# A change to a kernel

A Trainium2 kernel in raw Bass. Each change is traced through the code before it is run; then its result is given, and at the end why.

## The inputs

The reference program's inputs, by name, type and shape:

~~~text
L0_attn_x: float32 [4, 1024, 256]
L0_attn_Wq: float32 [256, 256]
L0_attn_bq: float32 [256]
L0_attn_Wk: float32 [256, 256]
L0_attn_bk: float32 [256]
L0_attn_Wv: float32 [256, 256]
L0_attn_bv: float32 [256]
L0_attn_Wo: float32 [256, 256]
L0_attn_bo: float32 [256]
L0_ffn_wf: float32 [256, 256]
L0_ffn_uf: float32 [256, 256]
L0_ffn_bf: float32 [256]
L0_ffn_wi: float32 [256, 256]
L0_ffn_ui: float32 [256, 256]
L0_ffn_bi: float32 [256]
L0_ffn_wc: float32 [256, 256]
L0_ffn_uc: float32 [256, 256]
L0_ffn_bc: float32 [256]
L0_ffn_wo: float32 [256, 256]
L0_ffn_uo: float32 [256, 256]
L0_ffn_bo: float32 [256]
L0_ffn_in_c: float32 [256]
L0_c: float32 [4, 256]
L0_wmod: float32 [256, 1536]
~~~

## The kernel

This version passes the check below. Parts that the changes do not touch are left out, as marked.

~~~python
from contextlib import ExitStack
import concourse.bass as bass
from concourse import mybir
F32 = mybir.dt.float32
BF16 = mybir.dt.bfloat16
F32R = mybir.dt.float32r
ALU = mybir.AluOpType
ACT = mybir.ActivationFunctionType
AX = mybir.AxisListType
P = 128
BATCH, L, D = 4, 1024, 256
HEADS = 16
DK = D // HEADS
DT = D // P
TT = L // P
HALF = L // 2
GROUPS = HEADS // 2
KT = L // P
STEPS = GROUPS * KT
LEAD = 13
LAG = 2
BANKS = 3
TURNS = 4
RING = 4
STACK = 3 * DK
ROWS = STACK + 3
TILE = 64
# ... lines 28 to 32 left out
GATE_RING = 4
WQ, WK, WV, WO, WF, WI, WC, WX, UF, UI, UC = range(11)
BQ, BK, BF, BI, BC, C0 = range(6)
BV, BO, BH = range(3)
# ... lines 37 to 48 left out
SPLIT_WEIGHTS = 2
LIMIT_GATES = 40
def pair_of_tiles(i, steps):
    k = steps.index(i)
    return [2 * k, 2 * k + 1]
V_CHUNKS = ((0, 4), (5, 5), (6, 6), (7, 7))
# ... lines 55 to 60 stand in the diff
    POST = [("oT", range(4)), ("wo", range(4))]
    FFN = [("h2T", range(4)), ("gate", range(6)), ("pre", range(4)), ("gate", range(6, 12))]
    def __init__(self, b, base, split_base, qkv, post, plan=None):
        self.b, self.base, self.split_base, self.qkv, self.post = b, base, split_base, qkv, post
        self.by_turns = plan is not None
        self.plan = self.of_steps() if plan is None else plan
        self.order, n = {}, [0, 0]
        for _, name, k in self.plan:
            self.order[name, k] = tuple(n)
# ... lines 70 to 80 stand in the diff
        of_next = [n for n, _ in self.QKV]
        plan = []
        for i, (name, k) in zip(free[2:], dense):
            if self.qkv if name in of_next else self.post:
                plan.append((i, name, k))
        for hp in range(GROUPS):
            if self.post or hp:
                plan.append((hp * KT + 2, "norm", hp))
            if self.qkv or hp < GROUPS - 1:
                plan.append((hp * KT + 4, "maxT", hp))
        return sorted(plan)
    def place(self, n):
# ... lines 93 to 96 left out
        return (2 * BANKS, 0, BANKS + 1, BANKS + 2)[(n - BESIDE_SCORES) % (1 + BANKS)]
    def place_before(self, n):
        same = [m for m in range(n) if self.places[m] == self.places[n]]
        return self.plan[same[-1]][1:] if same else None
# ... lines 101 to 118 stand in the diff
    def read(self, name, k):
        who = name in BY_ACT
        return self.base[who] + self.order[name, k][who] + 1
    def split(self, name, k):
        return self.split_base + self.features.index((name, k)) + 1
# ... lines 124 to 127 left out
PROLOGUE = planned(("modT", [0]), ("hT", range(4)), ("qk", range(4)), ("v", range(4)), ("modT", [1]),
                   ("mod_rows", range(4)), ("qk", range(4, 8)), ("from_c0", range(GATES)), ("maxT", [GROUPS - 1]))
BESIDE_SCORES = 18
# ... lines 131 to 136 left out
def phases():
    before = Phase(-1, (0, 0), 0, True, False, PROLOGUE)
    first = Phase(0, before.end(), 4, True, False)
    start, one = first.end(), Phase(1, (0, 0), 0, True, True)
    def between(b):
        n = b - 1
        return (start[0] + n * one.size[0], start[1] + n * one.size[1]), 8 + n * len(one.features)
    def mid(b):
        return Phase(b, *between(b), True, True)
    last = Phase(BATCH - 1, *between(BATCH - 1), False, True)
    after = Phase(BATCH, last.end(), last.split_base + len(last.features), False, True, TAIL)
    return before, first, mid, last, after
def freed(m, n):
    before = 4 * STEPS - 1
    return n - (BANKS if m >= BANKS else m + 1 + (before - m % BANKS) % BANKS) + 1
def maxima_run(ph, i):
    return ph.qkv or i < STEPS - LEAD
# ... lines 154 to 156 left out
def adaln_layer(nc, x, w_all, cols_in, rows_in, cT, wmod_in, pieces, x1_spill, pre_spill, out):
    ctx = ExitStack()
    with ctx:
        def sb(name, shape, dt=F32):
            return ctx.enter_context(nc.sbuf_tensor(name, shape, dt))[:]
        def pb(name, shape, dt=F32):
            return ctx.enter_context(nc.psum_tensor(name, shape, dt))[:]
        def sem(name):
            return ctx.enter_context(nc.semaphore(name))
# ... lines 166 to 169 left out
        w_hi = sb("w_hi", [P, 11, DT, D], F32R)
        w_lo = sb("w_lo", [P, 11, DT, D], F32R)
        cols = sb("cols", [P, 6, DT])
        rows = sb("rows", [P, 3, D])
# ... lines 174 to 176 left out
        f_hi = sb("f_hi", [P, DT, L], F32R)
        f_lo = sb("f_lo", [P, DT, L], F32R)
        cell = sb("cell", [P, DT, L])
        cell_hi = sb("cell_hi", [P, DT, HALF], F32R)
        cell_lo = sb("cell_lo", [P, DT, HALF], F32R)
        cell_sum = sb("cell_sum", [P, DT, HALF])
        gates = sb("gates", [P, GATE_RING, HALF])
        whole = sb("whole", [P, 2, HALF])
        parts = sb("parts", [P, 2, PIECES, HALF], F32R)
        attn = sb("attn", [P, 2, 2, D])
        pre = attn
# ... lines 188 to 199 left out
        mod_rows = sb("mod_rows", [P, 2, BATCH, D])
# ... lines 201 to 209 left out
        silu_wide = probs.rearrange("p a h l -> p (a h l)")[:, DT * 6 * D:DT * (6 * D + BATCH * P)].rearrange(
            "p (t b n) -> p t b n", t=DT, b=BATCH)
        raw = [(WQ, WO, gates.rearrange("p n l -> p (n l)")[:, 0:3 * DT * D]),
               (WO, WX, x1.rearrange("p n d -> p (n d)")),
               (WX, UC + 1, cell.rearrange("p t l -> p (t l)"))]
        stack_raw = stack.bitcast(F32)
        pre_all = stack_raw.rearrange("p s k l -> p (s k l)").rearrange("p (t n d) -> p t n d", t=BATCH, d=D)
        last_hi, last_lo = (stack[:, RING - 1, n, :].rearrange("p (t l) -> p t l", t=DT) for n in range(2))
        pre_last = parts.rearrange("p n c t -> p (n c t)").bitcast(F32).rearrange("p (n d) -> p n d", d=D)
        uo = cell_sum[:, 0, :].rearrange("p (t d) -> p t d", t=DT)
        x1_chunk = probs.rearrange("p a h l -> p (a h l)").rearrange("p (k t n d) -> p k t n d", k=4, t=BATCH - 1, d=D)
# ... lines 221 to 227 stand in the diff
        c_in = sem("c_in")
        mod_in = sem("mod_in")
        qkv_in = sem("qkv_in")
        rest_in = sem("rest_in")
# ... lines 232 to 245 left out
        cs_tanhed = sem("cs_tanhed")
        silu_ready = sem("silu_ready")
        gate_rows = sem("gate_rows")
        mod_ready = sem("mod_ready")
        scoresT_full = sem("scoresT_full")
        exp_done = sem("exp_done")
        pv_done = sem("pv_done")
        acc_used = sem("acc_used")
        scores_full = sem("scores_full")
        scores_used = sem("scores_used")
        max_seq = sem("max_seq")
        max_split = sem("max_split")
        max_loaded = sem("max_loaded")
        full = sem("full")
# ... lines 260 to 272 left out
        split_features = sem("split_features")
        cell_rounded = sem("cell_rounded")
        cell_split = sem("cell_split")
# ... lines 276 to 293 left out
        first_summed = sem("first_summed")
        last_tanh = [sem(f"last_tanh{n}") for n in range(2)]
        last_gated = [sem(f"last_gated{n}") for n in range(2)]
        result_ready = [sem(f"result_ready{n}") for n in range(2)]
        out_done = [sem(f"out_done{n}") for n in range(2)]
        block = ctx.enter_context(nc.Block())
        before, first, mid, last, after = phases()
        def q_of(slot, h):
            return stack[TILE * h:TILE * (h + 1), slot, 0, :]
        def k_of(slot, h):
            return stack[TILE * h:TILE * (h + 1), slot, 1, :]
        def head_rows(h, r, n, slot, qk):
            return stack_raw[TILE * h + r:TILE * h + r + n, slot, qk, :]
        def v_heads(v, c, n, h0=0, nh=HEADS):
            return v[:, c:c + n, h0 * VW:(h0 + nh) * VW].rearrange("p c (h e) -> p c h e", e=VW)
        def bank(ph, name, k):
            if ph.by_turns:
# ... lines 311 to 317 stand in the diff
            return ap.rearrange("p (c e) -> p c e", c=2)
        def tokens(ap):
            return ap.rearrange("(n p) d -> p n d", p=P)
        @block.tensor
        def _(pe):
            mm = nc.tensor.matmul
            def max_scores(ph, i, n):
                hp, kt = divmod(i + LEAD, KT)
                slot = hp % RING
                m = 4 * i + n
                h, kh = S_ORDER[n]
                if (kt, n) == (0, 0):
                    pe.wait_ge(stack_in[slot], 16 * len(BLOCKS) * (2 * ph.b + hp // RING + 1))
                wait_past(pe, scores_used, freed(m, 4 * (STEPS * ph.b + LEAD) + m))
                mm(scores[m % BANKS][:, :], q_of(slot, h)[0:STACK, kt * P:(kt + 1) * P],
# ... lines 333 to 345 stand in the diff
                h, qh = T_ORDER[n]
                if (kt, n) == (0, 0):
                    pe.wait_ge(max_loaded, 32 * (GROUPS * ph.b + hp + 1))
                mm(take_turn(ph, 4 * i + n)[:, :], k_of(slot, h)[0:ROWS, kt * P:(kt + 1) * P],
                   q_of(slot, h)[0:ROWS, qh * HALF:(qh + 1) * HALF], start=True, stop=True).then_inc(scoresT_full, 1)
            def weigh_values(ph, i):
                step = STEPS * ph.b + i - LAG
                hp, kt = divmod((i - LAG) % STEPS, KT)
                pe.wait_ge(exp_done, 4 * step + 4)
                if kt == 0:
                    wait_past(pe, acc_used, GROUPS * ph.b + hp)
                    pe.wait_ge(v_in[chunk_of(hp)], 16 * (ph.b + 1))
                for h in range(2):
                    for qh in range(2):
                        j = 32 * (2 * h + qh)
                        head = 2 * hp + h
                        one = mm(acc[j:j + 32, :], v_now[:, kt, head * VW:head * VW + 32],
                                 probs[:, step % (LAG + 1), h, qh * HALF:(qh + 1) * HALF],
                                 start=(kt == 0), stop=(kt == KT - 1))
                one.then_inc(pv_done, 1)
            def project_features(dst, et, operands, begins=True, ends=True):
                for hi, lo, u in operands:
                    for dt in range(DT):
# ... lines 369 to 371 left out
                        mm(dst, w1, hi[:, dt, :], start=begin, stop=False)
                        mm(dst, w1, lo[:, dt, :], start=False, stop=False)
                        one = mm(dst, w2, hi[:, dt, :], start=False, stop=end)
                return one
            def project_tokens(dst, u, k):
                for c in range(2):
                    for dt in range(DT):
                        t = slice((2 * k + c) * P, (2 * k + c + 1) * P)
                        mm(by_token(dst)[:, c, :], f_hi[:, dt, t], w_hi[:, u, dt, :], start=(dt == 0), stop=False)
                        mm(by_token(dst)[:, c, :], f_hi[:, dt, t], w_lo[:, u, dt, :], start=False, stop=False)
# ... lines 382 to 387 stand in the diff
                    one = nc.tensor.transpose(dst[:, c * P:(c + 1) * P], src[:, 4 * th + c, dt * P:(dt + 1) * P],
                                              ident[:, :])
                return one
            def wait_read(ph, name, k):
                pe.wait_ge(act_read if name in BY_ACT else dve_read, ph.read(name, k))
            def fill(ph, name, k):
                n = [(a, c) for _, a, c in ph.plan].index((name, k))
                if (name, k) in ph.late:
                    turn = ph.late.index((name, k))
                    if turn < BANKS:
                        pe.wait_ge(scores_used, 4 * STEPS * BATCH)
                    else:
                        wait_read(ph, *ph.late[turn - BANKS])
# ... lines 401 to 407 left out
                dst = bank(ph, name, k)
# ... lines 409 to 426 left out
                elif name == "qk":
                    th = k % 2
                    pe.wait_ge(split_features, ph.split("hT", 2 * th + 1))
                    half = slice(th * HALF, (th + 1) * HALF)
                    one = project_features(dst, k // 4, [(f_hi[:, :, half], f_lo[:, :, half], WQ + k // 2 % 2)])
                elif name == "v":
                    pe.wait_ge(split_features, ph.split("hT", 2 * (k // 2) + 1))
                    one = project_tokens(dst, WV, k)
                elif name == "wo":
                    pe.wait_ge(split_features, ph.split("oT", 2 * (k // 2) + 1))
                    one = project_tokens(dst, WO, k)
                elif name == "gate":
                    th, et, gate = k // 6, k // 3 % 2, k % 3
                    pe.wait_ge(split_features, ph.split("h2T", 2 * th + 1))
                    half = slice(th * HALF, (th + 1) * HALF)
                    operands = [(f_hi[:, :, half], f_lo[:, :, half], WF + gate)]
                    state_there = (ph.b, th) == (BATCH, 0)
                    if ph.b > 1 and not state_there:
                        pe.wait_ge(cell_split, 2 * (ph.b - 2) + th + 1)
                        operands.append((cell_hi, cell_lo, UF + gate) if ph.b < BATCH else (last_hi, last_lo, UF + gate))
                    one = project_features(dst, et, operands, begins=not state_there)
                elif name == "from_c0":
                    pe.wait_ge(rest_in, 32)
                    pe.wait_ge(columns_in, 16)
                    lo, hi, src = raw[2]
# ... lines 452 to 456 left out
                elif name == "pre":
                    pe.wait_ge(split_features, ph.split("h2T", 2 * (k // 2) + 1))
# ... lines 459 to 474 left out
                elif name == "mod_rows":
                    for c in range(2):
                        for kt in range(DT):
                            col = (GA, GB)[k // 2] * D
                            one = mm(by_token(dst)[:, c, :], silu_wide[:, kt, 2 * (k % 2) + c, :],
                                     wmod[:, kt, col:col + D], start=(kt == 0), stop=(kt == DT - 1))
                one.then_inc(full, 1)
            def state_part(k):
                if k == 3:
                    pe.wait_ge(acc_used, GROUPS * BATCH)
                if k > 3:
                    wait_read(after, "wo", k - 4)
                pe.wait_ge(cell_split, 2 * (BATCH - 2) + 1)
                project_features(bank(after, "gate", k), k // 3, [(cell_hi, cell_lo, UF + k % 3)],
# ... lines 489 to 508 stand in the diff
            pe.wait_ge(mod_in, 16)
            for _, name, k in before.plan[:BESIDE_SCORES]:
                if (name, k) == ("qk", 0):
# ... lines 512 to 514 left out
                if (name, k) == ("mod_rows", 0):
                    pe.wait_ge(silu_ready, 2)
                fill(before, name, k)
            wait_read(before, "mod_rows", 3)
            for i in range(STEPS - LEAD, STEPS):
# ... lines 520 to 522 left out
                if m < len(before.plan) - 1:
                    _, name, k = before.plan[m]
# ... lines 525 to 547 left out
        def _(act):
            run = nc.scalar.activation
            def exponentials(ph, i, tiles):
                step = STEPS * ph.b + i
                wait_past(act, pv_done, step - LAG)
                for n in tiles:
                    h, qh = T_ORDER[n]
                    m = 4 * i + n
                    act.wait_ge(scoresT_full, 4 * STEPS * ph.b + m + 1)
                    run(probs[:, step % (LAG + 1), h, qh * HALF:(qh + 1) * HALF], scoresT[ph.turn(m)[0]],
                        ACT.Exp).then_inc(exp_done, 1)
# ... lines 559 to 561 left out
            def evacuate(ph, name, k):
                if name not in BY_ACT:
                    return
                act.wait_ge(full, ph.full(name, k))
                src = bank(ph, name, k)
                th, dt = divmod(k, 2)
                half = slice(th * HALF, (th + 1) * HALF)
                if name == "maxT":
                    wait_past(act, max_loaded, 32 * (GROUPS * ph.b + k + 1))
                    nc.scalar.copy(max_rows[:, :], src.bitcast(BF16)[0:6 * TT, 0:P]).then_inc(act_read, 1)
                elif name in FEATURES:
                    at = ph.split(name, k)
                    if name == "oT" and ph.b == BATCH:
                        nc.scalar.copy(f_hi[:, dt, half], src).then_inc(act_read, 1)
                        return
                    if k >= 2 or name == "oT":
                        wait_past(act, split_features, at - 2)
                    else:
                        wait_past(act, split_done, qk_before(ph, name))
                    if name == "oT":
                        nc.scalar.copy(whole[:, k % 2, :], src).then_inc(act_read, 1)
                    else:
                        t, shift, scale = (ph.b + 1, SA, CA) if name == "hT" else (ph.b - 1, SB, CB)
                        run(whole[:, k % 2, :], src, ACT.Identity, bias=modT[:, shift, dt, bass.ds(t, 1)],
                            scale=modT[:, scale, dt, bass.ds(t, 1)]).then_inc(act_read, 1)
                elif name == "qk":
                    n, which, et = k, k // 2 % 2, k // 4
                    if n >= 2:
# ... lines 590 to 596 stand in the diff
                    b0 = 2 * (k % 2)
                    nc.scalar.copy(mod_rows[:, k // 2, b0:b0 + 2, :], by_token(src)).then_inc(act_read, 1)
                elif name == "gate":
                    et, gate = k // 3 % 2, k % 3
                    if k == 0:
                        act.wait_ge(cell_ready, 2 * ph.b)
                    elif k >= GATE_RING:
                        act.wait_ge(gate_sum, 4 * (ph.b - 1) + (k - GATE_RING) // 3 + 1)
                    bias = cols[:, BF + gate, et:et + 1]
                    if ph.b == 1:
# ... lines 607 to 621 stand in the diff
            run(cs_tanh[:, :, :], cs[:, :, :], ACT.Tanh, scale=0.5).then_inc(cs_tanhed, 1)
            act.wait_ge(qkv_in, 16)
            lo, hi, src = raw[0]
            nc.scalar.copy(w_hi[:, lo:hi, :, :].rearrange("p u t d -> p (u t d)"), src).then_inc(w_rounded, 1)
            act.wait_ge(mod_seq, 1)
            act.wait_ge(biases_ready, 1)
            for _, name, k in before.plan:
                evacuate(before, name, k)
                if (name, k) == ("qk", 3):
# ... lines 631 to 633 left out
                    for block, h, qk, part in BLOCKS:
                        if qk == 0:
                            act.dma_start(head_rows(h, block * DK, DK, 0, qk),
                                          part_of[qk, part, 0, h]).then_inc(stack_in[0], 16)
# ... lines 638 to 642 left out
            for _, name, k in after.plan:
                evacuate(after, name, k)
                if (name, k) in TANH_BEHIND:
                    chunk = TANH_BEHIND.index((name, k))
                    for n in range(2):
# ... lines 648 to 652 left out
                        run(r[:, :, :, :], r[:, :, :, :], ACT.Tanh).then_inc(last_tanh[n], 1)
        @block.vector
        def _(dve):
            v = nc.vector
            def maximum(ph, i, n):
                hp, kt = divmod(i + LEAD, KT)
                m = 4 * i + n
                h, kh = S_ORDER[n]
                dve.wait_ge(scores_full, 4 * (STEPS * ph.b + LEAD) + m + 1)
                col = (TT * h + kt) * 2 + kh
                v.tensor_reduce(max_half[:, hp % 2, col:col + 1], scores[m % BANKS][:, :], AX.X,
                                ALU.max).then_inc(scores_used, 1)
# ... lines 665 to 701 left out
            def split(ph, k):
                dve.wait_ge(act_read, ph.read("qk", k))
                wait_past(dve, parts_out[k % 2], 16 * (k // 2))
                src, hi, lo = whole[:, k % 2, :], parts[:, k % 2, 0, :], parts[:, k % 2, 1, :]
                v.tensor_copy(hi, src).then_inc(split_seq, 1)
                dve.wait_ge(split_seq, k + 1)
                v.tensor_tensor(lo, src, hi.bitcast(F32), ALU.subtract).then_inc(split_done, 1)
            def split_half_tile(ph, name, k):
                th, dt = divmod(k, 2)
                half = slice(th * HALF, (th + 1) * HALF)
                dve.wait_ge(act_read, ph.read(name, k))
                if name == "oT":
                    v.tensor_tensor(f_lo[:, dt, half], bank(ph, name, k), f_hi[:, dt, half].bitcast(F32),
                                    ALU.subtract).then_inc(split_features, 1)
                    return
                v.tensor_copy(f_hi[:, dt, half], whole[:, k % 2, :]).then_inc(rounded, 1)
                dve.wait_ge(rounded, ph.split(name, k) - (4 if ph.b == BATCH else 0))
                v.tensor_tensor(f_lo[:, dt, half], whole[:, k % 2, :], f_hi[:, dt, half].bitcast(F32),
                                ALU.subtract).then_inc(split_features, 1)
            def gate_operands(n):
                return (gates[:, (GATES * n + m) % GATE_RING, :] for m in range(GATES))
            def keep_cell(ph, n):
                th, et = divmod(n, 2)
                f, _, _ = gate_operands(n)
                dve.wait_ge(act_read, ph.read("gate", 3 * n))
# ... lines 727 to 729 left out
            def sum_gates(ph, n):
                th, et = divmod(n, 2)
                f, i, g = gate_operands(n)
                m = 4 * (ph.b - 1) + n
                dve.wait_ge(act_read, ph.read("gate", 3 * n + 2))
                dve.wait_ge(cell_ready, 2 * ph.b + (th if ph.b < BATCH else 0))
                v.scalar_tensor_tensor(i, i, 1.0, g, ALU.add, ALU.mult).then_inc(gate_seq, 1)
                dve.wait_ge(gate_seq, 2 * m + 2)
                twice = cell_sum[:, et, :] if ph.b < BATCH else cell[:, et, th * HALF:(th + 1) * HALF]
                v.tensor_tensor(twice, f, i, ALU.add).then_inc(gate_sum, 1)
            def evacuate(ph, name, k):
                if name not in ("norm", "v", "wo", "pre", "from_c0"):
                    return
                dve.wait_ge(full, ph.full(name, k))
                src = bank(ph, name, k)
                if name == "from_c0":
                    v.scalar_tensor_tensor(first_bias[:, k, :], src[:, 0:DT], 1.0 if k == 2 else 0.5, cols[:, BF + k, :],
                                           ALU.mult, ALU.add).then_inc(dve_read, 1)
                if name == "norm":
                    hp = (k - 1) % GROUPS
                    o = src.rearrange("p (c j e) -> p c j e", c=4, j=4)
                    v.reciprocal(inv_sum[:, :, :], o[:, :, :, DK]).then_inc(sums_inverted, 1)
                    dve.wait_ge(sums_inverted, GROUPS * ph.b + k)
                    for h in range(2):
                        head = 2 * hp + h
                        one = v.tensor_tensor(
                            o_tok.rearrange("p (q c) d -> p q c d", q=2)[:, :, :, head * DK:(head + 1) * DK],
                            o.rearrange("p c j e -> p j c e")[:, 2 * h:2 * h + 2, :, 0:DK],
                            inv_sum.rearrange("p c j -> p j c")[:, 2 * h:2 * h + 2, :].unsqueeze(3).to_broadcast(
                                [P, 2, 4, DK]), ALU.mult)
                    one.then_inc(dve_read, 1)
                elif name == "v":
                    wait_past(dve, v_in[-1], 16 * (ph.b + 1))
# ... lines 763 to 769 stand in the diff
                        first_key = v_heads(v_next, 0, 1)[0:1, 0, :, 0:DK]
                        one = v.tensor_scalar(first_key, first_key, 0.5, None, ALU.mult)
                    one.then_inc(dve_read, 1)
                elif name == "wo":
                    t = ph.b - 1
                    if k >= 2:
# ... lines 776 to 789 stand in the diff
                norm_stats(1, x1, [2 * k, 2 * k + 1])
            def add_last(k):
                if k == 0:
                    dve.wait_ge(pre_in, 16 * (BATCH - 1))
                dve.wait_ge(dve_read, after.read("pre", k))
                dve.wait_ge(full, after.full("fin", k))
                r, z, fin = result[k].rearrange("p t n d -> p t (n d)"), BATCH - 1, bank(after, "fin", k)
                two = slice(2 * k, 2 * k + 2)
                v.tensor_tensor(r[:, 0:2], fin.unsqueeze(1).to_broadcast([P, 2, HALF]),
                                pre_all[:, 0:2, two, :].rearrange("p t n d -> p t (n d)"), ALU.add).then_inc(first_summed, 1)
                v.tensor_tensor(r[:, 2], fin, pre_all[:, 2, two, :].rearrange("p n d -> p (n d)"), ALU.add)
                v.tensor_tensor(r[:, z], fin, pre_last[:, two, :].rearrange("p n d -> p (n d)"),
                                ALU.add).then_inc(dve_read, 1)
# ... lines 803 to 807 left out
            def add_residual_last(k, n):
# ... lines 809 to 811 left out
                if n == 0:
                    v.tensor_tensor(r[:, 0:2, :, :], r[:, 0:2, :, :], x1_chunk[:, k, 0:2], ALU.add).then_inc(
# ... lines 814 to 816 left out
                v.tensor_tensor(r[:, 3, :, :], r[:, 3, :, :], x1[:, 2 * k:2 * k + 2, :], ALU.add).then_inc(
# ... lines 818 to 822 left out
                norm_apply(1, BATCH - 1, x1, range(4 * th, 4 * th + 4))
            def steps(ph):
                for i in range(STEPS):
                    hp, kt = divmod(i, KT)
# ... lines 827 to 837 stand in the diff
                        norm_stats(0, xn, [2 * (i - 4), 2 * (i - 4) + 1])
                    if ph.qkv and i in (8, 9):
                        norm_moments(0, ph.b + 1, i - 8)
                    if ph.qkv and i in NORM1_APPLY:
                        norm_apply(0, ph.b + 1, xn, pair_of_tiles(i, NORM1_APPLY))
                    if ph.post and i in NORM2_STATS:
                        stats_after_attention(ph, NORM2_STATS.index(i))
                    if ph.post and i in NORM2_MOMENTS:
                        norm_moments(1, ph.b - 1, NORM2_MOMENTS.index(i))
                    if ph.post and i in NORM2_APPLY:
                        if ph.qkv:
                            dve.wait_ge(act_read, ph.read("hT", 3))
# ... lines 850 to 875 left out
            def lower_half_of_weights(u1, u2):
                lo, hi, src = raw[0]
# ... lines 878 to 881 left out
            def evacuate_modulation(k):
                dve.wait_ge(full, before.full("modT", k))
                v.tensor_copy(modT[:, 2 * k:2 * k + 2, :, :].rearrange("p m t b -> p (m t b)"),
                              bank(before, "modT", k)[:, 2 * k * DT * BATCH:(2 * k + 2) * DT * BATCH]).then_inc(dve_read, 1)
                dve.wait_ge(dve_read, before.read("modT", k))
                v.tensor_scalar(modT[:, 2 * k + 1, :, :], modT[:, 2 * k + 1, :, :], 1.0, None, ALU.add).then_inc(mod_seq, 1)
# ... lines 888 to 902 left out
            for i in range(STEPS - LEAD, STEPS):
# ... lines 904 to 910 left out
                _, name, k = before.plan[BESIDE_SCORES + min(i - (STEPS - LEAD), 7)]
# ... lines 912 to 952 left out
        def _(pool):
            g = nc.gpsimd
            def split(ph, k):
                n, m = k, 8 * (ph.b + 1) + k
                pool.wait_ge(act_read, ph.read("qk", k))
                wait_past(pool, parts_out[n % 2], 16 * (4 * (ph.b + 1) + n // 2))
                src, hi, lo = whole[:, n % 2, :], parts[:, n % 2, 0, :], parts[:, n % 2, 1, :]
                g.tensor_scalar(hi, src, 1.0, 0.0, ALU.mult, ALU.add).then_inc(split_seq, 1)
                pool.wait_ge(split_seq, m + 1)
                g.tensor_tensor(lo, src, hi.bitcast(F32), ALU.subtract).then_inc(split_done, 1)
            def split_half_tile(ph, name, k):
                th, dt = divmod(k, 2)
                half = slice(th * HALF, (th + 1) * HALF)
                pool.wait_ge(act_read, ph.read(name, k))
                g.tensor_scalar(f_hi[:, dt, half], whole[:, k % 2, :], 1.0, 0.0, ALU.mult, ALU.add).then_inc(rounded, 1)
                pool.wait_ge(rounded, ph.split(name, k))
                g.tensor_tensor(f_lo[:, dt, half], whole[:, k % 2, :], f_hi[:, dt, half].bitcast(F32),
                                ALU.subtract).then_inc(split_features, 1)
            def split_weight(n, u):
                lo, hi, src = raw[n]
                src = src.rearrange("p (u n) -> p u n", u=hi - lo)[:, u - lo, :]
                high, low = (w[:, u, :, :].rearrange("p t d -> p (t d)") for w in (w_hi, w_lo))
                g.tensor_scalar(high, src, 1.0, 0.0, ALU.mult, ALU.add).then_inc(rest_rounded, 1)
                pool.wait_ge(rest_rounded, u - WO + 1)
# ... lines 977 to 979 left out
            def split_cell(t, th, hi=cell_hi, lo=cell_lo):
                half = slice(th * HALF, (th + 1) * HALF)
                g.tensor_scalar(hi, cell[:, :, half], 1.0, 0.0, ALU.mult, ALU.add).then_inc(cell_rounded, 1)
                pool.wait_ge(cell_rounded, 2 * (t - 1) + th + 1)
                g.tensor_tensor(lo, cell[:, :, half], hi.bitcast(F32), ALU.subtract).then_inc(cell_split, 1)
            def advance_cell(ph, th):
                if th == 0 and ph.b > 1:
                    pool.wait_ge(full, ph.full("gate", 5))
                    split_cell(ph.b - 1, 1)
                halve_cell(ph, th)
                if th == 1:
                    pool.wait_ge(full, ph.full("gate", 11))
                    pool.wait_ge(cell_ready, 2 * ph.b + 1)
                    split_cell(ph.b, 0)
            def start_cell():
                pool.wait_ge(w_split, 4)
                for et in range(DT):
                    g.tensor_scalar(cell[:, et, :], cols[:, C0, et:et + 1].to_broadcast([P, L]), 1.0, 0.0, ALU.mult,
                                    ALU.add).then_inc(cell_ready, 1)
            def limit_gates(n, b, half):
                gate, sign, done = mod_rows[:, n, b, :], ga_bo[:, :], 5 * (BATCH * n + b)
                if half == 1:
                    g.tensor_scalar(gate, gate, 0.25, 1.0, ALU.max, ALU.mult).then_inc(gate_rows, 1)
                    pool.wait_ge(gate_rows, done + 4)
                    g.tensor_tensor(gate, gate, sign, ALU.mult).then_inc(gate_rows, 1)
# ... lines 1005 to 1008 left out
                if (n, b) == (0, 0):
                    pool.wait_ge(bias_in, 48)
                    pool.wait_ge(act_read, before.read("mod_rows", 3))
                g.tensor_scalar(sign, gate, 0.0, 2.0, ALU.is_ge, ALU.mult).then_inc(gate_rows, 1)
                pool.wait_ge(gate_rows, done + 1)
                g.tensor_scalar(sign, sign, 1.0, -1.0, ALU.mult, ALU.add).then_inc(gate_rows, 1)
                pool.wait_ge(gate_rows, done + 2)
                g.tensor_tensor(gate, gate, sign, ALU.mult).then_inc(gate_rows, 1)
                pool.wait_ge(gate_rows, done + 3)
            def prepare_post(i):
                n, weights = i - SPLIT_WEIGHTS, UC + 1 - WO
# ... lines 1020 to 1022 left out
                if n == WX - WO:
                    pool.wait_ge(full, before.full("from_c0", GATES - 1))
# ... lines 1025 to 1039 left out
            def bias_residual(ph):
                t = ph.b - 1
                pool.wait_ge(res_in, 16 * ph.b)
                g.tensor_tensor(ga_bo[:, :], mod_rows[:, 0, t, :], rows[:, BO, :], ALU.mult).then_inc(bias_gated, 1)
# ... lines 1044 to 1048 left out
            def add_residual(ph, k):
                pool.wait_ge(dve_read, ph.read("wo", k))
                pool.wait_ge(res_biased, ph.b)
                two = x1[:, 2 * k:2 * k + 2, :]
                g.tensor_tensor(two, attn[:, k % 2, :, :], two, ALU.add).then_inc(x1_ready, 1)
            def halve_cell(ph, th):
                pool.wait_ge(gate_sum, 4 * (ph.b - 1) + 2 * th + 2)
                g.tensor_scalar(cell[:, :, th * HALF:(th + 1) * HALF], cell_sum[:, :, :], 0.5, 0.0, ALU.mult,
                                ALU.add).then_inc(cell_ready, 1)
            def split_maxima(ph, hp):
                g_done = GROUPS * ph.b + hp + 1
                high, mid, low = (max_parts[:, :, n, :] for n in range(3))
                pool.wait_ge(max_seq, 4 * g_done + 1)
                wait_past(pool, max_loaded, 32 * g_done)
                g.tensor_scalar(high, neg_max[:, :, :], 1.0, 0.0, ALU.mult, ALU.add).then_inc(max_seq, 1)
# ... lines 1064 to 1066 left out
                g.tensor_scalar(mid, max_rest[:, :, :], 1.0, 0.0, ALU.mult, ALU.add).then_inc(max_seq, 1)
                pool.wait_ge(max_seq, 4 * g_done + 4)
                g.tensor_tensor(low, max_rest[:, :, :], mid, ALU.subtract).then_inc(max_split, 1)
# ... lines 1070 to 1122 left out
            for _, name, k in after.plan:
# ... lines 1124 to 1127 left out
                if (name, k) == ("wo", 3):
                    pool.wait_ge(uo_in, 16)
                    g.tensor_scalar(uo[:, :, :], uo[:, :, :], 0.5, 0.0, ALU.mult, ALU.add).then_inc(uo_halved, 1)
        @block.sync
        def _(sp):
            def load_stack(ph, hp):
# ... lines 1134 to 1140 left out
                for block, h, qk, part in BLOCKS:
# ... lines 1142 to 1144 left out
                    sp.dma_start(head_rows(h, r, DK, slot, qk), part_of[qk, part, h3, h]).then_inc(stack_in[slot], 16)
            def move_values(c, batch, groups_done):
                lo, hi = V_CHUNKS[c]
# ... lines 1148 to 1150 left out
            def place_maxima(ph, hp):
                slot = (hp + 1) % RING
                sp.wait_ge(act_read, ph.read("maxT", hp))
                for h in range(2):
                    row, half = TILE * h + STACK, 3 * TT
# ... lines 1156 to 1158 left out
            def store_parts(ph, k):
                et, which, th = k // 4, k // 2 % 2, k % 2
                sp.wait_ge(split_done, 8 * (ph.b + 1) + k + 1)
                dst = halves[bass.ds(ph.b + 1, 1), which, :, et * P:(et + 1) * P, th * HALF:(th + 1) * HALF]
                sp.dma_start(dst.rearrange("o c p t -> p (o c) t"), parts.bitcast(F32)[:, k % 2, :, :]).then_inc(parts_out[k % 2], 16)
            def load_residual(ph):
                sp.wait_ge(act_read, ph.base[1])
                sp.dma_start(x1[:, :, :], tokens(x[bass.ds(ph.b - 1, 1)].rearrange("o n d -> (o n) d"))).then_inc(res_in, 16)
            def store_pre(ph, k):
                t = ph.b - 1
                sp.wait_ge(dve_read, ph.read("pre", k))
                sp.dma_start(pre_spill[:, bass.ds(t, 1), 2 * k:2 * k + 2, :].rearrange("p o n d -> p (o n) d"),
                             pre[:, k % 2, :, :]).then_inc(pre_out[k % 2], 16)
# ... lines 1172 to 1218 left out
            def load_weights(n):
                lo, hi, dst = raw[n]
                sp.dma_start(dst, w_all[:, lo:hi].rearrange("p u t d -> p (u t d)")).then_inc(rest_in if n else qkv_in, 16)
            load_weights(0)
            for n in range(3):
                sp.dma_start(rows[:, n, :], rows_in[n].partition_broadcast(P)).then_inc(bias_in, 16)
# ... lines 1225 to 1262 left out
def kernel(**inputs):
# ... lines 1264 to 1269 left out
    columns = [a["L0_attn_bq"], a["L0_attn_bk"], a["L0_ffn_bf"], a["L0_ffn_bi"], a["L0_ffn_bc"], a["L0_ffn_in_c"]]
# ... lines 1271 to 1281 left out
    args = [nc.dram_tensor(f"in_{n}", v.shape, mybir.dt.from_np(v.dtype), kind="ExternalInput").ap() for n, v in arrays.items()]
    args += [nc.dram_tensor("pieces", (BATCH, 2, 3, D, L), BF16, kind="Internal").ap(),
             nc.dram_tensor("x1_spill", (P, BATCH, TT, D), F32, kind="Internal").ap(),
             nc.dram_tensor("pre_spill", (P, BATCH, TT, D), F32, kind="Internal").ap()]
    args.append(nc.dram_tensor("y", (BATCH, L, D), F32, kind="ExternalOutput").ap())
# ... lines 1287 to 1289 left out
~~~

## The check

Each version is built for the chip and then run in the instruction-level simulator with its race detector on. The run must end, and the outputs must be finite and agree with the reference within bounds. A version can fail by a data race, a semaphore race, a deadlock, NaN or inf, wrong values, a read of memory that it has not written, or a refusal by the build. The simulator fills memory that was never written with NaN and refuses most reads of bytes that still belong to an earlier tile.

## Change 1, to the kernel above

~~~diff
--- before.py
+++ after.py
@@ -55,6 +55,7 @@
 def chunk_of(hp):
     return max(0, hp - 4)
 FEATURES = ("oT", "hT", "h2T")
+PROJECTIONS = ("qk", "v", "wo", "gate", "pre")
 BY_ACT = ("maxT", "oT", "hT", "h2T", "qk", "gate", "mod_rows")
 class Phase:
     QKV = [("hT", range(4)), ("qk", range(8)), ("v", range(4))]
@@ -70,11 +71,10 @@
             n[name in BY_ACT] += 1
         self.size = tuple(n)
         self.places = [self.place(n) for n in range(len(self.plan))] if self.by_turns else []
-        late = [(name, k) for i, name, k in self.plan if i is not None and not maxima_run(self, i)]
-        self.late = late
+        self.late = [(name, k) for i, name, k in self.plan if i is not None and not maxima_run(self, i)]
+        self.at = {step: (name, k) for step, name, k in self.plan}
         self.ring = self.turn_of_banks()
         self.features = [(name, k) for _, name, k in self.plan if name in FEATURES]
-        self.at = {step: (name, k) for step, name, k in self.plan}
     def of_steps(self):
         free = [i for i in range(STEPS) if i % KT not in (2, 4)]
         dense = [(n, k) for n, ks in self.POST + self.QKV + self.FFN for k in ks]
@@ -101,18 +101,26 @@
     def turn_of_banks(self):
         if self.by_turns:
             return []
-        at = {i: (name, k) for i, name, k in self.plan}
+        at = self.at
         ring = []
         for i in range(STEPS):
-            ring += [4 * i + n for n in range(4)]
-            if i in at and at[i] not in self.late:
-                ring.append(at[i])
+            ring += [4 * i, 4 * i + 1]
+            if self.shares_ring(i):
+                ring += [at[i], at[i]]
+            ring += [4 * i + 2, 4 * i + 3]
         assert all(isinstance(user, int) for user in ring[-TURNS:])
         return ring
+    def shares_ring(self, i):
+        return i in self.at and self.at[i] not in self.late
+    def by_halves(self, name, k):
+        return not self.by_turns and name in PROJECTIONS and (name, k) not in self.late
     def in_a_row(self, i):
-        return i - 1 not in self.at or self.at[i - 1] in self.late
+        return not self.shares_ring(i) and not self.shares_ring(i - 1)
     def turn(self, user):
         n = self.ring.index(user)
+        return (n - len(self.ring)) % TURNS, self.ring[n - TURNS] if n >= TURNS else None
+    def second_turn(self, user):
+        n = self.ring.index(user) + 1
         return (n - len(self.ring)) % TURNS, self.ring[n - TURNS] if n >= TURNS else None
     def full(self, name, k):
         return sum(self.base) + sum(self.order[name, k]) + 1
@@ -221,7 +229,8 @@
         result = [buf.rearrange("p c e -> p (c e)")[:, 0:BATCH * 2 * D].rearrange("p (t n d) -> p t n d", t=BATCH, d=D)
                   for buf in (xn, v_next, o_tok, v_now)]
         halves = nc.dram_tensor("halves", (BATCH, 2, PIECES, D, L), F32, kind="Internal").ap()
-        scoresT = [pb(f"scoresT{i}", [P, HALF]) for i in range(TURNS)]
+        scoresT_pair = [pb(f"scoresT{i}", [P, 2, HALF]) for i in range(TURNS // 2)]
+        scoresT = [scoresT_pair[i // 2][:, i % 2, :] for i in range(TURNS)]
         scores = [pb(f"scores{i}", [P, HALF]) for i in range(BANKS)]
         acc = pb("acc", [P, HALF])
         turns = scoresT[3:] + scores + scoresT[:3] + [acc]
@@ -311,7 +320,11 @@
                 return turns[ph.places[sum(ph.order[name, k])]]
             if (name, k) in ph.late:
                 return scores[ph.late.index((name, k)) % BANKS]
+            if ph.by_halves(name, k):
+                return scoresT_pair[ph.turn((name, k))[0] // 2][:, :, 0:D]
             return scoresT[ph.turn((name, k))[0]]
+        def two_halves(ap):
+            return ap if len(ap.shape) == 3 else by_token(ap)
         def qk_before(ph, name):
             return 8 * (ph.b + 1) if name == "hT" else 8 * (ph.b + (2 if ph.qkv else 1 if not ph.by_turns else 0))
         def by_token(ap):
@@ -333,13 +346,15 @@
                    k_of(slot, h)[0:STACK, kh * HALF:(kh + 1) * HALF], start=True, stop=True).then_inc(scores_full, 1)
             def take_turn(ph, user):
                 place, prior = ph.turn(user)
+                if not isinstance(user, int):
+                    place, prior = ph.second_turn(user)
                 if prior is None:
                     wait_past(pe, exp_done, 4 * STEPS * ph.b - TURNS + place + 1)
                 elif isinstance(prior, int):
                     wait_past(pe, exp_done, 4 * STEPS * ph.b + prior + 1)
                 else:
                     wait_read(ph, *prior)
-                return scoresT[place]
+                return scoresT[ph.turn(user)[0]]
             def exponents(ph, i, n):
                 hp, kt = divmod(i, KT)
                 slot = hp % RING
@@ -382,6 +397,54 @@
                         one = mm(by_token(dst)[:, c, :], f_lo[:, dt, t], w_hi[:, u, dt, :], start=False,
                                  stop=(dt == DT - 1))
                 return one
+            def project_by_halves(dst, moving, swap):
+                for n, (weights, features) in enumerate(moving):
+                    for t in range(2):
+                        g = slice(TILE * (t ^ swap), TILE * (t ^ swap) + TILE)
+                        one = mm(dst[:, t, :], weights(t)[g], features(t)[g], start=(swap, n) == (0, 0),
+                                 stop=(swap, n) == (1, len(moving) - 1))
+                return one
+            def feature_products(et, operands):
+                rows_of = slice(et * P, (et + 1) * P)
+                for hi, lo, u in operands:
+                    for dt in range(DT):
+                        for w, f in ((w_hi, hi), (w_hi, lo), (w_lo, hi)):
+                            yield (lambda t, w=w, u=u, dt=dt: w[:, u, dt, rows_of],
+                                   lambda t, f=f, dt=dt: f[:, dt, t * D:(t + 1) * D])
+            def token_products(u, k):
+                for dt in range(DT):
+                    for f, w in ((f_hi, w_hi), (f_hi, w_lo), (f_lo, w_hi)):
+                        yield (lambda t, f=f, dt=dt: f[:, dt, (2 * k + t) * P:(2 * k + t + 1) * P],
+                               lambda t, w=w, dt=dt: w[:, u, dt, :])
+            def project(ph, name, k, swap):
+                dst = bank(ph, name, k)
+                if swap == 0:
+                    take_turn(ph, (name, k))
+                if name == "qk":
+                    th = k % 2
+                    if swap == 0:
+                        pe.wait_ge(split_features, ph.split("hT", 2 * th + 1))
+                    half = slice(th * HALF, (th + 1) * HALF)
+                    products = feature_products(k // 4, [(f_hi[:, :, half], f_lo[:, :, half], WQ + k // 2 % 2)])
+                elif name == "gate":
+                    th, et, gate = k // 6, k // 3 % 2, k % 3
+                    half = slice(th * HALF, (th + 1) * HALF)
+                    operands = [(f_hi[:, :, half], f_lo[:, :, half], WF + gate)]
+                    if swap == 0:
+                        pe.wait_ge(split_features, ph.split("h2T", 2 * th + 1))
+                    if ph.b > 1:
+                        operands.append((cell_hi, cell_lo, UF + gate))
+                        if swap == 0:
+                            pe.wait_ge(cell_split, 2 * (ph.b - 2) + th + 1)
+                    products = feature_products(et, operands)
+                else:
+                    source, u = {"v": ("hT", WV), "wo": ("oT", WO), "pre": ("h2T", WX)}[name]
+                    if swap == 0:
+                        pe.wait_ge(split_features, ph.split(source, 2 * (k // 2) + 1))
+                    products = token_products(u, k)
+                one = project_by_halves(dst, list(products), swap)
+                if swap == 1:
+                    one.then_inc(full, 1)
             def transpose_tokens(dst, src, k):
                 th, dt = divmod(k, 2)
                 for c in range(4):
@@ -489,20 +552,33 @@
                                  ends=False).then_inc(state_added, 1)
             def steps(ph, prior):
                 for i in range(STEPS):
+                    has_values = prior or i >= LAG
                     for n in range(4 if ph.in_a_row(i) else 2):
                         exponents(ph, i, n)
                     if maxima_run(ph, i):
                         for n in (0, 1):
                             max_scores(ph, i, n)
-                    if prior or i >= LAG:
+                    if ph.shares_ring(i) and ph.by_halves(*ph.at[i]):
+                        project(ph, *ph.at[i], swap=0)
+                        exponents(ph, i, 2)
+                        max_scores(ph, i, 2)
+                        project(ph, *ph.at[i], swap=1)
+                        exponents(ph, i, 3)
+                        max_scores(ph, i, 3)
+                        if has_values:
+                            weigh_values(ph, i)
+                        continue
+                    if has_values:
                         weigh_values(ph, i)
+                    if ph.shares_ring(i):
+                        fill(ph, *ph.at[i])
                     if not ph.in_a_row(i):
                         for n in (2, 3):
                             exponents(ph, i, n)
                     if maxima_run(ph, i):
                         for n in (2, 3):
                             max_scores(ph, i, n)
-                    if i in ph.at:
+                    if i in ph.at and not ph.shares_ring(i):
                         fill(ph, *ph.at[i])
             pe.wait_ge(consts, 1)
             pe.wait_ge(silu_ready, 1)
@@ -590,7 +666,7 @@
                         act.wait_ge(split_done, 8 * (ph.b + 1) + n - 1)
                     else:
                         act.wait_ge(split_features, ph.split("hT", n + 2))
-                    run(whole[:, n % 2, :], src, ACT.Identity,
+                    run(by_token(whole[:, n % 2, :]), two_halves(src), ACT.Identity,
                         bias=cols[:, BQ + which, et:et + 1],
                         scale=1.0 if which else SCALE).then_inc(act_read, 1)
                 elif name == "mod_rows":
@@ -607,15 +683,21 @@
                         if k == 0:
                             act.wait_ge(dve_read, before.read("from_c0", GATES - 1))
                         bias = first_bias[:, gate, et:et + 1]
-                    run(gates[:, k % GATE_RING, :], src, ACT.Tanh, bias=bias,
+                    run(by_token(gates[:, k % GATE_RING, :]), two_halves(src), ACT.Tanh, bias=bias,
                         scale=1.0 if gate == 2 else 0.5).then_inc(act_read, 1)
             def steps(ph, prior):
                 for i in range(STEPS):
-                    first_tiles = 4 if ph.in_a_row(i) else 2
-                    exponentials(ph, i, range(first_tiles))
+                    exponentials(ph, i, range(4 if ph.in_a_row(i) else 2))
                     if i % KT == LAG - 1 and (prior or i >= KT):
                         evacuate_output(ph, i // KT)
-                    exponentials(ph, i, range(first_tiles, 4))
+                    if ph.shares_ring(i):
+                        between = 3 if ph.by_halves(*ph.at[i]) else 2
+                        exponentials(ph, i, range(2, between))
+                        evacuate(ph, *ph.at[i])
+                        exponentials(ph, i, range(between, 4))
+                        continue
+                    if not ph.in_a_row(i):
+                        exponentials(ph, i, range(2, 4))
                     if i in ph.at:
                         evacuate(ph, *ph.at[i])
             act.wait_ge(c_in, 16)
@@ -763,7 +845,7 @@
                     bias = rows[:, BV, :].rearrange("p (h d) -> p h d", d=DK).unsqueeze(1).to_broadcast(
                         [P, 2, HEADS, DK])
                     one = v.tensor_tensor(v_heads(v_next, 2 * k, 2)[:, :, :, 0:DK],
-                                          src.rearrange("p (c h d) -> p c h d", c=2, d=DK), bias, ALU.add)
+                                          two_halves(src).rearrange("p c (h d) -> p c h d", d=DK), bias, ALU.add)
                     if k == 0:
                         one.then_inc(v_added, 1)
                         dve.wait_ge(v_added, ph.b + 2)
@@ -776,14 +858,14 @@
                         dve.wait_ge(x1_ready, 4 * t + k - 1)
                     if k == 0:
                         dve.wait_ge(res_biased, ph.b)
-                    v.tensor_tensor(attn[:, k % 2, :, :], by_token(src), mod_rows[:, 0, bass.ds(t, 1), :].to_broadcast(
+                    v.tensor_tensor(attn[:, k % 2, :, :], two_halves(src), mod_rows[:, 0, bass.ds(t, 1), :].to_broadcast(
                         [P, 2, D]), ALU.mult).then_inc(dve_read, 1)
                 elif name == "pre":
                     t = ph.b - 1
                     if k >= 2 and not ph.by_turns:
                         dve.wait_ge(pre_out[k % 2], 16 * (2 * t + 1))
                     dst = pre[:, k % 2, :, :] if not ph.by_turns else pre_last[:, 2 * k:2 * k + 2, :]
-                    v.tensor_tensor(dst, by_token(src), rows[:, BH:BH + 1, :].to_broadcast(
+                    v.tensor_tensor(dst, two_halves(src), rows[:, BH:BH + 1, :].to_broadcast(
                         [P, 2, D]), ALU.add).then_inc(dve_read, 1)
             def stats_after_attention(ph, k):
                 dve.wait_ge(x1_ready, 4 * (ph.b - 1) + k + 1)
@@ -827,11 +909,17 @@
                     of_next = ph.qkv or hp < GROUPS - 1
                     if kt == 3 and of_next:
                         split_maxima(ph, hp, 0)
+                    ahead = 4
+                    if ph.shares_ring(i):
+                        ahead = 3 if ph.by_halves(*ph.at[i]) else 2
                     if maxima_run(ph, i):
-                        for n in range(4):
+                        for n in range(ahead):
                             maximum(ph, i, n)
                     if i in ph.at:
                         evacuate(ph, *ph.at[i])
+                    if maxima_run(ph, i):
+                        for n in range(ahead, 4):
+                            maximum(ph, i, n)
                     if ph.qkv and i == 4:
                         dve.wait_ge(xn_in, 16 * (ph.b + 1))
                     if ph.qkv and 4 <= i < 8:
~~~

### Trace

1. The diff in order.
- `PROJECTIONS` is added, and `self.at` is built before the ring.
- The ring now holds a sharing user twice, between tiles 4i+1 and 4i+2. `shares_ring`, `by_halves` and `second_turn` are new, and `in_a_row` changes.
- The four `scoresT` banks become two pair tensors [P,2,512], sliced back into four.
- `bank` returns [P,2,256] for halved projections. `two_halves` is added.
- `take_turn` waits for the second turn's prior user.
- `project_by_halves`, `feature_products`, `token_products` and `project` are added.
- The PE, Activation and Vector step loops are reordered, and the evacuations take 3-D sources.

2. Space and pair alignment. PSUM holds 2 pairs of 4 KiB, 3 scores and acc: 4+3+1 = 8 banks. Could a projection straddle two pairs? Its first ring index is 4i+2 plus twice the earlier sharers, which is even. The ring length, 256 plus twice the sharers, is even too. The place is therefore 0 or 2, and `scoresT_pair[place // 2]` is exactly the two turns taken. Closed.

3. Ring reuse at a sharing step, with at[i] at index n. Its priors n-4 and n-3 are tiles 4(i-1)+2 and 4(i-1)+3. Waiting for the second (`exp_done` 4(i-1)+4) covers the first, since one engine increments `exp_done` in tile order. Tiles 4i+2 and 4i+3 follow 4i and 4i+1. Tiles 4(i+1) and 4(i+1)+1 find at[i] as prior and run `wait_read`. First sharer, first phase: norm starts at hp 1 (step 10), maxT 0 is at step 4, and `free[2:]` starts at 3, so no sharer has index below 4.

4. Phase ends. Dense work takes 44 of the 46 entries of `free[2:]`, so 62 and 63 stay empty. The last four entries are tiles 252..255 at places 0..3, and the assert holds. `4*STEPS*b - TURNS + place + 1` is right for the next phase.

5. Phase 0 has no exponent to wait for. Its plan has 16+8+7 = 31 sharers, so the length is 318 and tile 0 moves to place 2, formerly place 1. Who last used those banks? The prologue's users 22..25 are from_c0 0..2 in scoresT 2, 3, 0 and maxT in scoresT 1. Tile 0 waits `max_loaded` 32, which follows the read of maxT. That transpose needs maxima up to i=58, and the Vector loop evacuates entry `BESIDE_SCORES + min(i-51, 7)`, so from_c0 precedes on that queue. The Vector tail is partly left out, but the old rotation put tile 1 on from_c0's bank with the same cover. All four banks are covered by one chain, so rotation does not matter.

6. Deadlock at a halved step with i%8 == 1, say i=25 (qk 5). Activation does exp 0 and 1, then `evacuate_output`, which needs the group's last values product. PE now issues `weigh_values` last. Does PE need anything behind `evacuate_output`? Swap 0 needs `exp_done` of step 24 and split features. Tile 2 needs exp 0, tile 3 needs exp 1, and score 3 needs `scores_used` from maximum 0. All are in front, so PE reaches `weigh_values`, which needs exp of step 23. Step 26 then waits `acc_used`, which Activation now supplies. No cycle.

7. Other halved steps. Activation does exp 0,1,2, evacuates, then exp 3. Vector takes maxima 0,1,2, evacuates, then maximum 3. PE order: tiles 0,1; scores 0,1; swap 0; tile 2, score 2; swap 1 (`full`); tile 3, score 3. Both consumers match this order. For a non-halved sharer PE fills before tiles 2 and 3, and both consumers use 2 as the split. A non-sharing step after a sharer gives 2 then 2 on PE and Activation. Vector takes all 4 maxima; score 2 waits on nothing Vector holds back.

8. Could an earlier fill need Vector work from later in its own step? hT 0 is at step 14, moments at 8 and 9. The tuple `NORM1_APPLY` is left out, so its last entries cannot be compared with 14; nothing printed makes a cycle. maxT at kt 4 follows `split_maxima` at kt 3. oT 0 at 3 follows norm at 2.

9. Late users. In the last phase i≥51 is late: pre 2 and 3, gates 6..11, maxT 6. `by_halves` is false for them, `bank` gives a flat score bank, and they fill at the end of the step as before. `two_halves` turns the flat source into [P,2,256], and prologue qk and v likewise.

10. Arithmetic. For qk, swap 0 gives t=0 partitions 0..63 and t=1 partitions 64..127; swap 1 exchanges them, so each half sums all 128 rows over both dt and three products. Defaults in the lambdas bind `w`, `f`, `u`, `dt`. Output columns t*256.. go to half t, and tokens 2k+t go to half t. Cell operands slice [P,2,512] correctly.

11. Accumulation flags. `start` is true only for (swap,n) = (0,0), once in each bank. Tile 2 and score 2, issued between the swaps, start groups in other banks: tile 2 in the other pair. The Trainium skill's page on PSUM gives the zero region as one 2 KiB bank, so neither open sum loses its bits.

12. Row tiles. The PSUM page says different row tiles must not write one bank × quadrant at once. Within a swap, bank A receives only one row tile and bank B the other. At the boundary bank A passes from rows 0..63 to rows 64..127. The last swap 0 product is on rows 64..127 in bank B, and swap 1's first product needs those same rows; tile 2 and score 2, 512 columns each, lie between. The skill's TensorE page says matmuls start and complete in program order. Rows 64..127 cannot stream the new product before the older t=1 product, which ends no earlier than t=0's. Bank B's new writer comes after that one. This closes by array occupancy and the intervening tiles rather than by a semaphore, so some risk stays.

13. Operands and lifetimes. Activation and Vector read fp32 across two banks by a free-dimension step of 512, with dim 0 stepping one row, from PSUM, which they may read. `full` rises only after swap 1, so `gate 5` and `gate 11` waits still protect `cell_hi`. K=64 at partition 0 or 64 matches the tile starts already used. maxT's `bitcast(BF16)` acts on a contiguous slice.

14. Weighing: ring, flags, orders and shapes close. The riskiest new access is swap 1's write into banks just written by the other row tile, closed by in-order matmuls with `exponents(ph, i, 2)` and `max_scores(ph, i, 2)` between. The forecast is a pass, with a bank conflict or a hidden tuple at step 14 as remaining doubts.

Verdict before the run: it passes the check (chance of passing: 75 in 100).

### Result

The version failed with a data race.

~~~text
PsumBankConflict: PSUM bank conflict (core 0): PE WRITE(scoresT0) and the earlier PE WRITE(scoresT0) both use PSUM bank 0, partitions 0-31, and nothing orders them: the earlier instruction is PE instruction #470 and engine PE is only synchronized with PE instructions through #456. PSUM collision: two Tensor Engine matmuls from different row tiles (stationary operands at SBUF partitions 0 and 64, tiling mode 64x128) write the same PSUM bank quadrant (partitions 0-127 and 0-127) without ordering. The PE array runs different row tiles of one tiling mode concurrently; on trn2 this is NRT error 1004 (PSUM_COLLISION) at 4 or more fp32 columns per matmul and silently wrong sums at 1-2 columns.
Prior Instruction I-821 :  PE Matmult out=[dt.float32@scoresT0_set:[[1024, 128], [1, 256]]] in=[dt.float32r@f_hi_set+1024:[[2048, 64], [1, 256]], dt.float32r@w_lo_set+256:[[5632, 64], [1, 128]]] start_tensor_calc=False stop_tensor_calc=False tile_size=(64, 128) tile_position=(0, 0) 
Current Instruction I-827 :  PE Matmult out=[dt.float32@scoresT0_set:[[1024, 128], [1, 256]]] in=[dt.float32r@f_hi_set+131072:[[2048, 64], [1, 256]], dt.float32r@w_hi_set+360448:[[5632, 64], [1, 128]]] start_tensor_calc=False stop_tensor_calc=False tile_size=(64, 128) tile_position=(64, 0) 
~~~

## Trying a fix

The message pairs two products of the first qk projection, both writing bank `scoresT0`. The earlier, PE #470, is the swap 0 product with `w_lo`, dt 1, t=0, on row tile 0. The current one is swap 1's first product, t=0, on row tile 64. Counting matmuls back from #470 gives ten products, then score 1, score 0 and tile 1, so #456 is tile 0: tile 2's `exp_done` wait supplies exactly that. The exchange `t ^ swap` brought the second row tile into an open bank, and tile 2 and score 2 between the swaps order nothing. A repair can make swap 1 wait for completion of swap 0's last products in both banks. Tile 2 follows them on PE and already increments `scoresT_full`, so its count serves without a new semaphore. All halved projections use this one call.

~~~diff
--- before.py
+++ after.py
@@ -563,4 +563,5 @@
                         exponents(ph, i, 2)
                         max_scores(ph, i, 2)
+                        pe.wait_ge(scoresT_full, 4 * STEPS * ph.b + 4 * i + 3)
                         project(ph, *ph.at[i], swap=1)
                         exponents(ph, i, 3)
~~~

Tile 2 raises `scoresT_full` to 4*STEPS*b + 4i + 3, the value Activation waits for. PE matmuls complete in order, so both banks' swap 0 writes are then finished. Tile 3's increment is issued after the wait, so the count does not race. Tile 2 needs only exponential 0, already in front, so no cycle appears. Other banks change row tiles only behind reads. What remains is a fault hidden behind this first message, or in the left-out lines. Chance of passing: 83 in 100.

The patched version passed the check.

The run confirms that one wait before swap 1 orders both banks for every halved projection; the patched version was not run on a chip. It cures the fault and keeps the two row tiles. Waiting for tile 2, which follows swap 0's last product, also gives up the overlap of that tile and of swap 0's end with swap 1. No left-out line had to be guessed, and no second fault showed.

## Why change 1 failed

The rule that decides is on the Trainium skill's PSUM page: different row tiles may not write one bank at the same time, and software must order them.

Before the change, `project_features` and `project_tokens` summed over all 128 rows in each product, so an open sum never changed its row tile. A bank passed to another user only behind a wait for its reader.

Harm on a chip is unclear. The message gives error 1004. Yet the skill's TensorE page measures matmuls starting and ending in program order, and the last t=0 product of swap 0 is followed by a t=1 product on the rows that swap 1 needs first. This spacing was not run on a chip.

The trace in hindsight. Step 12 went wrong. It found the exact boundary and the right rule, then ended: "This closes by array occupancy and the intervening tiles rather than by a semaphore". It treated in-order matmuls as ordering between row tiles. The PSUM page it cited asks software for synchronisation, and the TensorE page shows matmuls of different row tiles running concurrently with starts about 4 ns apart.

The printed code showed the gap. In `project`, every wait under `swap == 0` precedes swap 0, and `full` rises only after swap 1. Tile 2's increment of `scoresT_full` does follow swap 0, but in the failing version PE did not wait for it before swap 1. The patched version does.

Step 14 repeated the closure, though it kept a bank conflict as a doubt. Step 9's list of late users is also short: norm 7 at step 58 is late in the last phase. That does not alter the result.

To carry over. When matmuls of two different row tiles of one tiling mode write the same PSUM bank and quadrant, in one sum split by contraction rows or in separate sums, look for a wait on the first matmul's completion, or an explicit drain, before the second writes. Issue order and matmuls to other banks in between do not supply it.
